# A change to a kernel

A Trainium2 kernel in raw Bass for eight cores. Each change is traced through the code before it is run; then its result is given, and at the end why.

## The inputs

From the reference program:

~~~python
kernel_name = 'mk_seq_postln_d1_jaxref_2048_ff2b0a'
def setup_inputs(seed: int = 0):
    np.random.seed(seed)
    _w = jnp.asarray
    def _L0_attn_setup():
        import jax, jax.numpy as jnp
        import numpy as np
        H = 16
        KVH = 4
        D = 128
        HID = 2048
        EPS = 1e-06
        GROUPS = H // KVH
        def elu_plus_one(x):
            return jax.nn.elu(x) + 1.0
        def _repeat_kv(x, b, s):
            x = x.reshape(b, s, KVH, 1, D)
            x = jnp.broadcast_to(x, (b, s, KVH, GROUPS, D))
            return x.reshape(b, s, H * D)
        def _split_heads(x, b, s, nh):
            return x.reshape(b, s, nh, D).transpose(0, 2, 1, 3)
        key = jax.random.key(seed)
        ks = jax.random.split(key, 8)
        s = 0.02
        return {'hidden_states': jax.random.normal(ks[0], (2, 4096, HID), jnp.float32), 'Wq': jax.random.normal(ks[1], (H * D, HID), jnp.float32) * s, 'bq': jnp.zeros((H * D,), jnp.float32), 'Wk': jax.random.normal(ks[2], (KVH * D, HID), jnp.float32) * s, 'bk': jnp.zeros((KVH * D,), jnp.float32), 'Wv': jax.random.normal(ks[3], (KVH * D, HID), jnp.float32) * s, 'bv': jnp.zeros((KVH * D,), jnp.float32), 'Wo': jax.random.normal(ks[4], (HID, H * D), jnp.float32) * s}
    _L0_attn_in = _L0_attn_setup()
    def _L0_ffn_setup():
        import jax, jax.numpy as jnp
        import numpy as np
        D_MODEL = 2048
        D_FF = 8192
        def absmean_quant(w):
            scale = jnp.mean(jnp.abs(w))
            mask = (jnp.abs(w) >= scale * 0.7).astype(w.dtype)
            return jnp.sign(w) * mask
        key = jax.random.key(seed)
        k_x, k_w1, k_w2 = jax.random.split(key, 3)
        x = jax.random.normal(k_x, (4, 4096, D_MODEL), dtype=jnp.float32)
        w1 = jax.random.normal(k_w1, (D_FF, D_MODEL), dtype=jnp.float32)
        b1 = jnp.zeros((D_FF,), dtype=jnp.float32)
        w2 = jax.random.normal(k_w2, (D_MODEL, D_FF), dtype=jnp.float32)
        b2 = jnp.zeros((D_MODEL,), dtype=jnp.float32)
        return {'x': x, 'w1': w1, 'b1': b1, 'w2': w2, 'b2': b2}
    _L0_ffn_in = _L0_ffn_setup()
    _d = {
        "L0_attn_hidden_states": _L0_attn_in["hidden_states"],
        "L0_attn_Wq": _L0_attn_in["Wq"],
        "L0_attn_bq": _L0_attn_in["bq"],
        "L0_attn_Wk": _L0_attn_in["Wk"],
        "L0_attn_bk": _L0_attn_in["bk"],
        "L0_attn_Wv": _L0_attn_in["Wv"],
        "L0_attn_bv": _L0_attn_in["bv"],
        "L0_attn_Wo": _L0_attn_in["Wo"],
        "L0_ffn_w1": _L0_ffn_in["w1"],
        "L0_ffn_b1": _L0_ffn_in["b1"],
        "L0_ffn_w2": _L0_ffn_in["w2"],
        "L0_ffn_b2": _L0_ffn_in["b2"],
    }
    _x0 = _d["L0_attn_hidden_states"]
    _d["L0_attn_hidden_states"] = jax.random.normal(jax.random.fold_in(jax.random.key(seed), 1), (4, 4096, 2048), dtype=_x0.dtype)
    del _x0
    return _d
~~~

## The kernel

This version passes the check below. Parts that the changes do not touch are left out, as marked.

~~~python
import contextlib
import numpy as np
import concourse.bass as bass
import concourse.mybir as mybir
from concourse.bass_utils import run_bass_kernel_spmd
F32 = mybir.dt.float32
BF16 = mybir.dt.bfloat16
FP8 = mybir.dt.float8e4
U8 = mybir.dt.uint8
I32 = mybir.dt.int32
U16 = mybir.dt.uint16
AF = mybir.ActivationFunctionType
# ... lines 13 to 21 left out
KB = 1024
# ... lines 23 to 28 left out
NW_WO = 20
NW_ATT = NW_KV + NW_Q
NW_FULL = NW_ATT + NW_WO
NW_HALF = 2 * (128 - NW_FULL)
NW_ALL = NW_FULL + NW_HALF
# ... lines 34 to 40 stand in the diff
    return range(upto(sc), upto(sc + 1))
def w_behind_q(n):
    return range(NW_KV + n // 2, NW_KV + (n + 1) // 2) if n < 2 * NW_Q else range(0)
def w_behind_wo(i):
    def upto(i):
        return min(NW_WO, (5 * i + 11) // 12)
    return range(NW_ATT + upto(i), NW_ATT + upto(i + 1))
def w_behind_u(u):
    n = THR2_QUAD - 2
# ... lines 50 to 53 left out
QORD += [(ic, t) for t in range(4) for ic in range(13, 16)]
ITEMS = [(0, 0), (0, 1), (1, 0), (1, 1), (0, 2), (0, 3), (1, 2), (1, 3)]
ITEMS += [(c, g) for c in range(2, NCH) for g in range(4)]
LAST = {c: ITEMS.index((c, 3)) for c in range(NCH)}
ENDS = {i: c for c, i in LAST.items()}
# ... lines 59 to 71 stand in the diff
def build_nc():
    nc = bass.Bass("TRN2", target_bir_lowering=False)
    es = contextlib.ExitStack()
    def din(name, shape):
        return nc.dram_tensor(name, shape, F32, kind="ExternalInput").ap()
# ... lines 77 to 85 left out
    bk = din("bk", [128, 512])
    bv = din("bv", [128, 512])
    b1 = din("b1", [128, 64])
    b2 = din("b2", [128, 2048])
    out = nc.dram_tensor("out", [2048, 2048], F32, kind="ExternalOutput").ap()
# ... lines 91 to 98 stand in the diff
    MA = nc.alloc_sbuf_tensor("MA", [128, 4096], F32)
    MB = nc.alloc_sbuf_tensor("MB", [128, 4096], F32)
    MC = nc.alloc_sbuf_tensor("MC", [128, 3072], F32)
    r1, r1f = R1.ap(), R1.bitcast(F32).ap()
# ... lines 103 to 109 stand in the diff
    r1i, r3i, rwi, mbi, mci = [t.bitcast(I32).ap() for t in (R1, R3, RW, MB, MC)]
    r1h, mch = R1.bitcast(U16).ap(), MC.bitcast(U16).ap()
    ident = nc.alloc_sbuf_tensor("ident", [128, 128], BF16).ap()
    KV = nc.alloc_sbuf_tensor("KV", [128, 1024], BF16)
    kvsb, ksrep = KV.ap()[:, 0:512], KV.ap()[:, 512:1024]
# ... lines 115 to 129 left out
    def x_oth(blk, dc):
        return r3[:, blk * 8192 + dc * 512: blk * 8192 + (dc + 1) * 512]
    def x_own(t, dc):
        return r1[:, t * 8192 + dc * 512: t * 8192 + (dc + 1) * 512]
    def x_quarter(blk, q):
        base = r3 if blk < 4 else r1
        o = (blk % 4) * 8192 + q * 2048
        return base[:, o:o + 2048]
    def wk_sb(dc):
        return rw[:, dc * 512:(dc + 1) * 512]
    def wv_sb(dc):
        return rw[:, 8192 + dc * 512: 8192 + (dc + 1) * 512]
    def stage(j):
        return maf[:, j * 2048:(j + 1) * 2048] if j < 2 else mbf[:, 0:2048]
# ... lines 144 to 147 left out
    b8t = mb8[:, 8 * KB:10 * KB]
    def kb1(sc):
        if sc < 8:
            return maf[:, (sc % 4) * 512:(sc % 4 + 1) * 512]
# ... lines 152 to 156 left out
    def sk_sb(sc):
        if sc < 8:
            return mab[:, 4096 + (sc % 4) * 512: 4096 + (sc % 4 + 1) * 512]
# ... lines 160 to 177 left out
    def attn(t, ic):
        return r3[:, t * 8192 + ic * 512: t * 8192 + (ic + 1) * 512]
    def attn_chunk(c, ic):
        o = (c // 4) * 8192 + ic * 512 + (c % 4) * 128
        return r3[:, o:o + 128]
    def x1T_chunk(c, half):
        v = r3.rearrange("p (t dc s) -> p t dc s", t=4, dc=16)
        return v[:, c // 4, half * 8:(half + 1) * 8, (c % 4) * 128:(c % 4 + 1) * 128]
    def wo_sb(ic, g):
        base, o = (rw, 0) if g < 2 else (r1, 0)
        o += ic * 1024 + (g % 2) * 512
        return base[:, o:o + 512]
    def wo_pair(half, pr):
        base, o = (rw, 0) if half == 0 else (r1, 0)
        return base[:, o + pr * 2048: o + (pr + 1) * 2048]
# ... lines 193 to 197 left out
    def w1q_sb(k):
        return mc8[:, (k % 4) * 2048:(k % 4 + 1) * 2048]
    def w2_tile(r):
        pair, k, i = r // 32, (r % 32) // 4, r % 4
        return w2h[2 * pair + i // 2, 2 * k + i % 2]
    pm1_u, pm1_i = mbu[:, 8 * KB:10 * KB], mbi[:, 2 * KB:2 * KB + 512]
    def pm2_u(r):
        return mcu[:, 8 * KB:10 * KB] if r % 2 == 0 else KV.bitcast(U8).ap()
    def pm2_i(r):
        return mci[:, 2 * KB:2 * KB + 512] if r % 2 == 0 else KV.bitcast(I32).ap()
    def w1q_u(k):
        return mcu[:, (k % 4) * 2048:(k % 4 + 1) * 2048]
    def w1q_i(k):
        return mci[:, (k % 4) * 512:(k % 4 + 1) * 512]
    def raw_at(k, i):
        if k == 0:
            return "mb", (8 + 2 * i) * KB
# ... lines 215 to 251 stand in the diff
    def dsum_u(j):
        return r1u[:, (60 + 2 * j) * KB:(62 + 2 * j) * KB]
    def dsum_i(j):
        return r1i[:, (15 + j // 2) * KB + (j % 2) * 512:(15 + j // 2) * KB + (j % 2) * 512 + 512]
    def dsum_8(j):
        return r18[:, (60 + 2 * j) * KB:(62 + 2 * j) * KB]
    def a_raw(x):
        return r1[:, (x % 4) * 4096:(x % 4 + 1) * 4096]
# ... lines 260 to 263 left out
    def a_25(x):
        o = 16384 + (x % 2) * 3072
        return r1[:, o:o + 2048]
    def a_1(x):
        o = 18432 + (x % 2) * 3072
        return r1[:, o:o + 1024]
# ... lines 270 to 281 left out
    def w_sum(j, i):
        o = (j % 2) * 5120 + i * 1024
        return rw8[:, o:o + 1024]
    def xblk(P, hf, th):
        o = (2 * P + th) * 8192 + hf * 4096
        return r3[:, o:o + 4096]
    def xsum(P, i):
        o = (P * 3 + i) * 4096
        return r1[:, o:o + 4096]
# ... lines 291 to 295 left out
    def hb_half(P, half):
        base, o = (rw, 13312) if P == 0 else (r1, 30720)
        return base[:, o + half * 1024: o + (half + 1) * 1024]
# ... lines 299 to 304 left out
    def sems(name, n):
        return [sem(f"{name}{i}") for i in range(n)]
    d_bq, d_b1, d_bk, d_bv, d_b2 = [sem(n) for n in ("d_bq", "d_b1", "d_bk", "d_bv", "d_b2")]
    d_wk, d_wv, d_x0, d_xq = sems("d_wk", 4), sems("d_wv", 4), sems("d_x0_", 4), sems("d_xq", 4)
    d_x = sems("d_x", 8)
    d_st = sems("d_st", 3)
    d_h = sems("d_h", 3)
    d_wq = sems("d_wq", 3)
    d_wo = sems("d_wo", 2)
    d_yi, d_y, d_x1 = sems("d_yi", 3), sems("d_y", 3), sems("d_x1_", 3)
    d_hs = sems("d_hs", 4)
# ... lines 316 to 322 stand in the diff
                         "t_cl", "t_m", "t_z")]
    (v_init, v_kb, v_sk, v_sv, v_kvev, v_m, v_sq, v_at, v_y, v_bn, v_ag, v_x1, v_xb, v_thr,
     v_b, v_w1, v_p2, v_c, v_bz, v_ln, v_lt, v_bs, v_q, v_wk, v_as, v_s, v_d) = [
        sem(n) for n in ("v_init", "v_kb", "v_sk", "v_sv", "v_kvev", "v_m", "v_sq", "v_at", "v_y",
                         "v_bn", "v_ag", "v_x1", "v_xb", "v_thr", "v_b", "v_w1", "v_p2", "v_c",
                         "v_bz", "v_ln", "v_lt", "v_bs", "v_q", "v_wk", "v_as", "v_s", "v_d")]
    a_e, a_abs, a_eq, a_l, a_r, a_x1T, a_ls, a_rs, a_h, a_c, a_ls2, a_rs2, a_n1, a_n2, a_cv = [
        sem(n) for n in ("a_e", "a_abs", "a_eq", "a_l", "a_r", "a_x1T", "a_ls", "a_rs", "a_h",
                         "a_c", "a_ls2", "a_rs2", "a_n1", "a_n2", "a_cv")]
    p_id, p_b2, p_bs, p_q, p_w1, p_w2, p_s = [
        sem(n) for n in ("p_id", "p_b2", "p_bs", "p_q", "p_w1", "p_w2", "p_s")]
    M1, M4, M5, M6, M7, M2, M3 = range(1, 8)
    def n_m(u, i):
        return 7 * (u - NU_CL) + i
# ... lines 337 to 350 left out
    def m_bank(u, i):
        return (n_m(u, i) - 1) % 8
    THR2_BANK = m_bank(THR2_QUAD, M7)
# ... lines 354 to 357 left out
    N_ST = [sum(w_slot(b) == j for b in range(NW_FULL)) for j in range(3)]
    def w_tile(i):
        return w1h[i] if i < 64 else w2h[(i - 64) // 16, (i - 64) % 16]
    def w_half(u):
        return w_tile(NW_FULL + u // 2)[:, (u % 2) * 1024:(u % 2 + 1) * 1024]
# ... lines 363 to 371 stand in the diff
        return 16 * (r // 2 + 1)
    def n_prod(n):
        return 4 if n in CLASSICAL else 7
    P_BASE = [sum(n_prod(m) for m in range(n)) for n in range(NQ2 + 1)]
    C_BASE = [sum(4 if m in CLASSICAL else 12 for m in range(n)) for n in range(NQ2 + 1)]
# ... lines 377 to 386 left out
        return C_BASE[n] + k
    STRASSEN_X = [x for x in range(64) if x // 4 not in CLASSICAL]
    def n_as(x, i):
        return 4 * STRASSEN_X.index(x) + i
    def n_bz(n):
# ... lines 392 to 399 stand in the diff
        return 3 * k + 2
    def n_s7(k):
        return 3 * k + 3
    def n_s3(k):
        return 24 + 2 * k + 1
    def n_s4(k):
        return 24 + 2 * k + 2
    D6, D7, D1 = 1, 2, 3
# ... lines 408 to 413 left out
    V6, V7, V3, V4, V1, V0R, V3R = range(1, 8)
    def n_cv(k, i):
        return 7 * k + i
    def cs_signal(k, i):
        return d_cs[(k % 2) * 4 + i]
    def n_cs(k):
        return 16 * (k // 2 + 1)
    def step(x):
        return divmod(x - X_CODE, 3)
    def p_tiles(x):
        k, ph = step(x)
        return range(32 + 4 * k + 2 * ph, 34 + 4 * k + 2 * ph) if 0 <= k < 8 and ph < 2 else range(0)
    def sync_program(e):
# ... lines 427 to 449 left out
        def load_w1(k):
            if k >= 2:
                e.wait_ge(v_w1, k - 1)
# ... lines 453 to 455 left out
        def load_half(u):
            if u < 2:
                e.wait_ge(a_abs, NW_FULL)
            elif u == 2:
# ... lines 460 to 467 left out
        def load_pre(r):
            if r == 0:
                e.wait_ge(a_abs, NW_ALL)
            elif r == 1:
                e.wait_ge(d_x1[2], 16 * 5)
            else:
                e.wait_ge(v_p2, r - 1)
# ... lines 475 to 514 stand in the diff
                e.dma_start(out=zs[2 * n + tt, :, 0:1024], in_=zrow(tt)[:, 0:1024]).then_inc(d_zs, 16)
        def prefill(n):
            p, t = n // 8, n % 8
            e.wait_ge(d_zs, 32 * n)
            e.wait_ge(v_bz, n_bz(n - 1))
            if n == 8:
                for i in range(4):
                    e.wait_ge(cs_signal(6, i), n_cs(6))
# ... lines 523 to 528 left out
        def load_a(x):
# ... lines 530 to 532 left out
            elif x % 4 == 0:
                e.wait_ge(d_hs[(n % 8) // 2], n_hs(31))
            if x < 3:
                e.wait_ge(t_m, n_m(62, M3))
            elif x == 3:
                e.wait_ge(t_m, n_m(63, M3))
# ... lines 539 to 541 left out
        for u in range(NU):
            for h in w_behind_u(u - 1) if u >= 1 else ():
                if h + 3 < NW_HALF:
                    load_half(h + 3)
            if u == PRE_U0 - 1:
                load_pre(0)
# ... lines 548 to 582 stand in the diff
                store_z(x // 4 - 1)
            if x % 4 == 0 and 2 <= x // 4 <= 9:
# ... lines 585 to 592 stand in the diff
            if q >= 1:
                e.dma_start(out=rw[:, q * 2048:(q + 1) * 2048], in_=wkh[q]).then_inc(d_wk[q], 16)
            e.dma_start(out=x_quarter(0, q), in_=xb[0, q]).then_inc(d_x0[q], 16)
        for q in range(4):
            e.dma_start(out=rw[:, 8192 + q * 2048: 8192 + (q + 1) * 2048],
# ... lines 598 to 600 left out
        e.affine_select(ident, ident, pattern=[[-1, 128]], compare_op=ALU.is_equal, fill=0.0,
                        base=0, channel_multiplier=1).then_inc(p_id)
# ... lines 603 to 637 left out
        def sum_block(j, i):
            a11, a12 = w_half_block(2 * j, 0), w_half_block(2 * j, 1)
            a21, a22 = w_half_block(2 * j + 1, 0), w_half_block(2 * j + 1, 1)
            if i == Q5:
                if j < 3:
                    e.wait_ge(v_w1, 2 * j + 1)
                else:
                    e.wait_ge(p_w1, n_w1(2 * j))
                if j >= 4:
                    e.wait_ge(t_m, n_m(2 * (j - 2) + 1, M3))
                e.tensor_tensor(w_sum(j, 0), a11, a12, ALU.add, saturate=False).then_inc(p_q)
            else:
                if i == Q1:
                    if j < 3:
                        e.wait_ge(v_w1, 2 * j + 2)
# ... lines 653 to 657 left out
        def join_w1(k):
            e.wait_ge(v_w1, k + 1)
            e.tensor_tensor(w1q_i(k), w1q_i(k), pm1_i, ALU.add).then_inc(p_w1)
        def join_w2(r):
            e.wait_ge(v_p2, r + 1)
            e.wait_ge(a_n2, r + 1)
# ... lines 664 to 670 stand in the diff
            j, P = u // 2, u % 2
            if j + 1 < 32:
                if j + 1 >= 3:
# ... lines 674 to 684 stand in the diff
            if i == D1:
                e.wait_ge(d_ds[0], 16 * (2 * k + 1))
            elif i == D6:
                e.wait_ge(p_w2, r0 + 4)
                if k == 0:
                    e.wait_ge(d_hs[2], n_hs(31))
                    e.wait_ge(d_hs[3], n_hs(31))
                else:
                    e.wait_ge(d_ds[0], 16 * 2 * k)
# ... lines 694 to 725 stand in the diff
            e.wait_ge(v_sv, sc + 1)
            for h in range(4):
                ins = e.matmul(PB[4 + h][:, 0:129], sk_sb(sc)[:, h * 128:(h + 1) * 128],
                               sv_sb(sc)[:, h * 129:(h + 1) * 129],
                               start=(sc == 0), stop=(sc == NSC - 1))
            ins.then_inc(t_kv)
        def quarter(blk, q, w, done):
            for c in range(4):
                if q == 0 and w is wv_sb:
                    e.wait_ge(v_kb, 4 * blk + c + 1)
                elif q == 0 and blk == 1:
# ... lines 737 to 819 left out
        def threshold(no, bank):
            e.wait_ge(v_thr, N_THR[no] + no + 2)
            e.matmul(PB[bank][:, 0:1], ones, thr[:, 6:7], start=True, stop=True).then_inc(t_thr)
        for i, (c, g) in enumerate(ITEMS):
# ... lines 824 to 826 left out
            elif i <= 3:
# ... lines 828 to 834 left out
            for ic in range(16):
                ins = e.matmul(PB[WO_BANK[i % 4]], attn_chunk(c, ic), wo_sb(ic, g),
                               start=(ic == 0), stop=(ic == 15))
            ins.then_inc(t_wo)
            if i < 2:
# ... lines 840 to 846 stand in the diff
            e.wait_ge(v_w1, 2 * j + 2)
            for o, (th, par) in enumerate(((0, 0), (0, 1), (1, 0), (1, 1))):
                if u == 0:
                    e.wait_ge(v_y, (60, 62, 63, 64)[o])
                    e.wait_ge(a_x1T, 16)
# ... lines 852 to 866 left out
        def product(u, i, w, x):
# ... lines 868 to 870 left out
            ins.then_inc(t_m)
        for u in range(NU_CL, NU):
# ... lines 873 to 880 left out
            elif u >= NU_CL + 2:
# ... lines 882 to 889 left out
            if u == THR2_QUAD:
# ... lines 891 to 905 left out
            if u == THR2_QUAD:
# ... lines 907 to 919 left out
            product(u, M3, w_half_block(2 * j, 0), xblk(P, 0, 1))
        def bank_free(n, i):
# ... lines 922 to 924 left out
            elif m == 0:
                e.wait_ge(v_q, n_q(62, VC22))
            elif m == 1:
                e.wait_ge(a_c, n_c(63, C1))
                e.wait_ge(v_q, n_q(63, VF2))
            elif m == 2:
                e.wait_ge(a_c, n_c(63, C4))
            elif m == 3:
                e.wait_ge(a_c, n_c(63, C5))
            else:
                e.wait_ge(v_q, n_q(63, (VH1, VF, VH2, VC22)[m - 4]))
        def b_ready(n, s, i):
            k = 2 * s + 1
# ... lines 938 to 953 stand in the diff
                    if s == 0:
                        bank_free(n, i)
                    for kk in range(2):
                        for fh in range(2):
                            for j in range(4):
                                b = kk * 2048 + fh * 1024 + j * 256 + tt * 128
                                ins = e.matmul(PB[z_bank(n, i)], a_raw(x)[:, b:b + 128],
                                               b_raw(2 * s + kk, 2 * o + fh)[:, j * 512:(j + 1) * 512],
# ... lines 962 to 964 left out
        def strassen(n, s):
            x = 4 * n + s
            for i in range(7):
# ... lines 968 to 970 left out
                if i == 0:
                    e.wait_ge(d_ha[x % 4], 16 * (x // 4 + 1))
                else:
                    a = (0, 0, 1, 2, 4, 0, 0)[i]
                    if a:
# ... lines 976 to 983 stand in the diff
                        both = kk * 1024 + j * 256
                        a = (a_raw(x)[:, raw + 1152:raw + 1280], a_raw(x)[:, raw:raw + 128],
                             a_25(x)[:, both:both + 128], a_1(x)[:, part:part + 128],
                             a_raw(x)[:, raw + 1024:raw + 1152], a_25(x)[:, both + 128:both + 256],
                             a_raw(x)[:, raw + 128:raw + 256])[i]
# ... lines 989 to 997 left out
    def vector_program(e):
        e.wait_ge(d_wk[0], 16)
        e.tensor_copy(rw[:, 0:2048], stage(0)).then_inc(v_wk)
# ... lines 1001 to 1015 left out
        def add_bk(sc, bank):
# ... lines 1017 to 1019 left out
            elif sc >= 10:
                e.wait_ge(v_sk, sc - 1)
            e.tensor_tensor(kb1(sc), PB[bank], bk1bc, ALU.add).then_inc(v_kb)
        def make_sk(sc):
# ... lines 1024 to 1027 left out
            elif sc >= 10:
                e.wait_ge(t_kv, sc - 1)
            e.scalar_tensor_tensor(sk_sb(sc), ek(sc), 1.0, kb1(sc), ALU.min, ALU.max).then_inc(v_sk)
        def make_sv(sc, bank):
# ... lines 1032 to 1034 left out
            elif sc >= 10:
# ... lines 1036 to 1070 left out
        def begin_threshold(no):
            b = N_THR[no] + no
            if no == 0:
# ... lines 1074 to 1084 left out
        def finish_threshold(no):
            b = N_THR[no] + no
            e.wait_ge(t_thr, no + 1)
            bank = 4 if no == 0 else THR2_BANK
            e.tensor_scalar(thr[:, 4:5], PB[bank][:, 0:1], C24, CBAR, ALU.mult, ALU.add).then_inc(v_thr)
            e.wait_ge(v_thr, b + 3)
            e.tensor_scalar(thr[:, 2 * no + 1:2 * no + 2], thr[:, 4:5], C07, TINY, ALU.mult,
                            ALU.max).then_inc(v_thr)
            e.wait_ge(v_thr, b + 4)
            e.tensor_scalar(thr[:, 2 * no:2 * no + 1], thr[:, 2 * no + 1:2 * no + 2], -1.0, None,
                            ALU.mult).then_inc(v_thr)
            e.wait_ge(v_thr, b + 5)
            if no == 1:
                e.tensor_scalar(thr[:, 5:6], thr[:, 3:4], -BELOW, None, ALU.mult).then_inc(v_thr)
        def ternary_w1(k):
            e.wait_ge(d_st[k % 2], w1_load_no(k))
            if k >= 1:
                e.wait_ge(v_w1, k)
# ... lines 1103 to 1106 left out
            e.scalar_tensor_tensor(w1q_sb(k), stage(k % 2), thr[:, 1:2], b8t,
                                   ALU.is_ge, ALU.subtract, saturate=False).then_inc(v_w1)
        def mask_w1(k):
# ... lines 1110 to 1112 left out
            else:
                e.wait_ge(t_m, n_m(2 * (k // 2 - 2) + 1, M3))
            e.tensor_scalar(w1q_u(k), stage(k % 2), thr[:, 0:1], BITS_N, ALU.is_le, ALU.mult)
            if k == 6:
                e.wait_ge(v_w1, 6)
            else:
                e.wait_ge(p_w1, n_w1(k - 1))
            e.tensor_scalar(pm1_u, stage(k % 2), thr[:, 1:2], BITS_P, ALU.is_ge, ALU.mult).then_inc(v_w1)
        def mask_w2(r):
            e.wait_ge(w2_signal(r), w2_load_no(r))
            if r >= 2:
                e.wait_ge(p_w2, r - 1)
            e.tensor_scalar(pm2_u(r), w2_stage(r), thr[:, 3:4], BITS_P if r < 32 else STEP,
                            ALU.is_ge, ALU.mult).then_inc(v_p2)
# ... lines 1127 to 1145 left out
        for i, (c, g) in enumerate(ITEMS):
# ... lines 1147 to 1153 left out
            if i < 2:
                normalise(62 + i)
            if i >= 1:
                bn_item(i - 1)
            if i - 2 in ENDS:
# ... lines 1159 to 1165 stand in the diff
        bn_item(63)
        finish_chunk(15)
        e.wait_ge(a_x1T, 16)
        e.tensor_tensor(xsum(0, 0), xblk(0, 0, 0), xblk(0, 1, 1), ALU.add).then_inc(v_bs)
        e.tensor_tensor(xsum(0, 2), xblk(0, 1, 0), xblk(0, 1, 1), ALU.add).then_inc(v_bs)
# ... lines 1171 to 1182 left out
        def sum_m3(u):
            e.wait_ge(t_m, n_m(u, M3))
            e.tensor_tensor(tq(u, 2), PB[m_bank(u, M3)], tq(u, 2), ALU.add).then_inc(v_q)
            e.wait_ge(v_q, n_q(u, VH2))
            e.tensor_tensor(tq(u, 0), PB[m_bank(u, M3)], tq(u, 0), ALU.add).then_inc(v_q)
        for u in range(NU_CL, NU):
# ... lines 1189 to 1193 left out
            if u == THR2_QUAD:
# ... lines 1195 to 1201 left out
            e.wait_ge(t_m, n_m(u, M6))
            e.tensor_tensor(tq(u, 0), PB[m_bank(u, M6)], tq(u, 0), ALU.add).then_inc(v_q)
            e.wait_ge(t_m, n_m(u, M7))
            e.wait_ge(v_q, n_q(u, VF2))
            e.tensor_tensor(tq(u, 3), PB[m_bank(u, M7)], tq(u, 3), ALU.add).then_inc(v_q)
            e.wait_ge(t_m, n_m(u, M2))
            e.tensor_tensor(tq(u, 1), PB[m_bank(u, M2)], tq(u, 1), ALU.add).then_inc(v_q)
            e.wait_ge(v_q, n_q(u, VH1))
# ... lines 1210 to 1221 stand in the diff
            if x - 2 in STRASSEN_X:
                e.wait_ge(t_z, T_BASE[x - 1])
            elif x == STRASSEN_X[0]:
                e.wait_ge(t_m, n_m(63, M3))
            e.tensor_tensor(a_25(x).rearrange("p (kk j t) -> p kk j t", kk=2, j=4), v[:, :, 0], v[:, :, 1],
                            ALU.add).then_inc(v_as)
            e.tensor_tensor(a_1(x).rearrange("p (kk j t) -> p kk j t", kk=2, j=4), a_part(x, 0, 0), a_part(x, 1, 1),
                            ALU.add).then_inc(v_as)
            e.wait_ge(v_as, n_as(x, 2))
            e.tensor_tensor(a_part(x, 0, 1), a_part(x, 0, 1), a_part(x, 0, 0), ALU.subtract).then_inc(v_as)
# ... lines 1232 to 1240 stand in the diff
            if k == 0:
                e.wait_ge(a_h, n_h(63, H22))
# ... lines 1243 to 1249 stand in the diff
            if k % 2 == 0:
                e.wait_ge(t_z, T_BASE[5 + k // 2])
            e.wait_ge(v_s, n_s7(7))
            e.tensor_tensor(b_raw(k, 2), b_raw(k, 2), b_raw(k, 3), ALU.subtract, saturate=False).then_inc(v_s)
            e.tensor_tensor(b_raw(k, 1), b_raw(k, 1), b_raw(k, 0), ALU.subtract, saturate=False).then_inc(v_s)
        def code_differences(k):
            r0 = 32 + 4 * k
            e.wait_ge(p_s, n_d(k, D7))
            e.scalar_tensor_tensor(w2_h(r0 + 2), w2_h(r0 + 2), OFFSET, w2_h(r0 + 3),
                                   ALU.add, ALU.subtract).then_inc(v_d)
            e.scalar_tensor_tensor(w2_h(r0 + 1), w2_h(r0 + 1), OFFSET, w2_h(r0),
                                   ALU.add, ALU.subtract).then_inc(v_d)
# ... lines 1262 to 1330 left out
        e.wait_ge(v_q, n_q(NU - 1, VC22))
        for x in range(64):
            n = x // 4
            if x + 1 in STRASSEN_X:
                a_sums(x + 1)
# ... lines 1336 to 1349 stand in the diff
            if x == 4:
                sum_raw(7)
# ... lines 1352 to 1364 stand in the diff
        normalise_z(15, 1)
    def scalar_program(e):
        def abs_tile(i):
            j = w_slot(i)
            e.wait_ge(d_st[j], N_W[i])
# ... lines 1370 to 1451 left out
                if u == 0 and o in (0, 3):
                    evict_x1T(14 if o == 0 else 15)
            for h in w_behind_u(u):
                abs_half(h)
        def neg_w2(r):
# ... lines 1457 to 1466 stand in the diff
            e.activation(w2_u(r), w2_8(r), AF.Relu, scale=BITS_N).then_inc(a_n2)
        def code_w2(r):
            k, i = (r - 32) // 4, r % 4
            e.wait_ge(w2_signal(r), w2_load_no(r))
            if k >= 2:
                e.wait_ge(cs_signal(k, i), n_cs(k - 2))
# ... lines 1473 to 1479 stand in the diff
        def value_of_sum(k, i):
            j = 1 if i == V7 else 0
            e.wait_ge(p_s, n_d(k, {V6: D6, V7: D7, V1: D1}[i]))
            e.activation(dsum_8(j), dsum_u(j), AF.Identity, bias=c_pair, scale=1.0 / STEP,
                         saturate=False).then_inc(a_cv)
        def value_of_difference(k, i):
            r = 32 + 4 * k + i
            e.wait_ge(v_d, n_d3(k) if i == 2 else n_d4(k))
            e.activation(w2_8(r), w2_u(r), AF.Identity, bias=c_pair, scale=1.0 / STEP,
                         saturate=False).then_inc(a_cv)
        def value_of_block(k, i):
            r = 32 + 4 * k + i
            e.wait_ge(p_s, n_d(k, D1))
            e.wait_ge(v_d, n_d4(k))
            e.activation(w2_8(r), w2_u(r), AF.Identity, bias=c_none, scale=1.0 / STEP,
                         saturate=False).then_inc(a_cv)
        def codes(x):
# ... lines 1497 to 1514 stand in the diff
                e.wait_ge(a_h, n_h(u - 2, H22))
            e.activation(tq(u, slot), PB[m_bank(u, i)], AF.Copy).then_inc(a_c)
        for u in range(NU_CL, NU):
            halves = list(w_behind_u(u))
            if u > NU_CL:
# ... lines 1520 to 1525 left out
                abs_half(h)
            copy_product(u, M4, C4, 1)
            copy_product(u, M5, C5, 2)
            if u > NU_CL:
                e.wait_ge(v_q, n_q(u - 1, VC22))
# ... lines 1531 to 1537 stand in the diff
            e.wait_ge(v_q, n_q(u, VF))
            gelu(u, 0, 0, tq(u, 3))
            e.wait_ge(v_q, n_q(u, VC21))
            gelu(u, 0, 1, tq(u, 1))
        store_hid(NU - 1, 0)
        e.wait_ge(v_q, n_q(NU - 1, VC12))
        gelu(NU - 1, 1, 0, tq(NU - 1, 2))
        e.wait_ge(v_q, n_q(NU - 1, VC22))
        gelu(NU - 1, 1, 1, tq(NU - 1, 0))
        store_hid(NU - 1, 1)
        def prefill_first():
# ... lines 1549 to 1556 stand in the diff
            e.wait_ge(d_out, 32 * (n - 8))
            for tt in range(2):
                c = 2 * (n % 8) + tt
                e.dma_start(out=zrow(tt)[:, 1024:2048], in_=x1s[c, :, 1024:2048]).then_inc(d_zp, 16)
                e.dma_start(out=zrow(tt)[:, 0:1024], in_=zs[c, :, 0:1024]).then_inc(d_zp, 16)
# ... lines 1562 to 1568 left out
            e.activation(lnv[:, tt:tt + 1], mv[:, 2 * tt + 1:2 * tt + 2], AF.Ln, bias=c_eps_ln).then_inc(a_ls2)
            e.wait_ge(a_ls2, t + 1)
            e.activation(rstd[:, tt:tt + 1], lnv[:, tt:tt + 1], AF.Exp, scale=-0.5).then_inc(a_rs2)
        def store_out(t):
            for o, m in ((0, 2048),) if t < 15 else ((0, 1024), (1024, 1024)):
# ... lines 1574 to 1583 stand in the diff
            rstd_z(2 * (n - 8) + 1)
            store_out(2 * (n - 8))
            store_out(2 * (n - 8) + 1)
            if n < 15:
                prefill_next(n + 1)
# ... lines 1589 to 1638 left out
~~~

## The check

Each version is built for the chip and then run in the instruction-level simulator with its race detector on. The run must end, and the outputs must be finite and agree with the reference within bounds. A version can fail by a data race, a semaphore race, a deadlock, NaN or inf, wrong values, a read of memory that it has not written, or a refusal by the build. The simulator fills memory that was never written with NaN and refuses most reads of bytes that still belong to an earlier tile. The race detector takes semaphore waits and drains, with what follows from them, as order. Queue order serves between TensorE's matmuls and transposes, except in the row-tile case below; on another engine it does not order a compute instruction's write after an earlier compute instruction's read, whatever the distance. It also counts as data races, when nothing orders them, two engines on one PSUM bank and 32-partition quadrant, reads included; two matmuls from different row tiles of one tiling mode into one bank and quadrant; and two Pool instructions in which different Q7 cores both read or both write the same 16 partitions, the cores being counted from each operand's start partition. A wait on an engine's compute instruction covers its earlier compute instructions. Most reads of SBUF or PSUM bytes last written under another tensor's name are refused, padding included.

## Change 1, to the kernel above

~~~diff
--- before.py
+++ after.py
@@ -34,7 +34,7 @@
 NW_COL2 = NW_ALL - 64
 NU = 64
 NU_CL = 4
-THR2_QUAD = 38
+THR2_QUAD = 32
 def w_behind_kv(sc):
     def upto(sc):
         return max(0, (sc - W_KV0) // 2) if sc <= 16 else 4 + (NW_KV - 4) * (sc - 16) // (NSC - 16)
@@ -59,13 +59,13 @@
 WO_BANK = [7, 1, 2, 0]
 CL_BANK = [[3, 1, 2, 0], [4, 7, 5, 6], [0, 1, 2, 3], [4, 5, 6, 7]]
 THR1_ITEM = 30
+THR1_PE = 33
 W1_PRE = 4
 PRE_ITEM = [48, 52, 56, 60]
-N_PRE = 26
-PRE_U0 = 38
+PRE_U0 = 32
 NQ2 = 16
 CLASSICAL = (0, 1)
-X_CODE = 6
+X_CODE = 5
 BITS_P, BITS_N = 56.0, 184.0
 STEP = 16.0
 OFFSET = float(0x2020)
@@ -91,8 +91,8 @@
     x1s = nc.dram_tensor("x1s", [16, 128, 2048], F32, kind="Internal").ap()
     hd = nc.dram_tensor("hd", [8, 128, 64 * 256], BF16, kind="Internal").ap()
     zs = nc.dram_tensor("zs", [16, 128, 2048], F32, kind="Internal").ap()
-    w2qd = nc.dram_tensor("w2qd", [64, 128, 2048], FP8, kind="Internal").ap()
-    w2sd = nc.dram_tensor("w2sd", [24, 128, 2048], FP8, kind="Internal").ap()
+    w2p0 = nc.dram_tensor("w2p0", [4, 128, 16 * KB], FP8, kind="Internal").ap()
+    w2p1 = nc.dram_tensor("w2p1", [8, 128, 14 * KB], FP8, kind="Internal").ap()
     R1 = nc.alloc_sbuf_tensor("R1", [128, 32768], BF16)
     R3 = nc.alloc_sbuf_tensor("R3", [128, 32768], BF16)
     RW = nc.alloc_sbuf_tensor("RW", [128, 16384], BF16)
@@ -103,7 +103,7 @@
     r3, r3f, r38 = R3.ap(), R3.bitcast(F32).ap(), R3.bitcast(FP8).ap()
     r18 = R1.bitcast(FP8).ap()
     rw, rwf, rw8 = RW.ap(), RW.bitcast(F32).ap(), RW.bitcast(FP8).ap()
-    maf, mab = MA.ap(), MA.bitcast(BF16).ap()
+    maf, mab, ma8 = MA.ap(), MA.bitcast(BF16).ap(), MA.bitcast(FP8).ap()
     mbf, mbb, mb8 = MB.ap(), MB.bitcast(BF16).ap(), MB.bitcast(FP8).ap()
     mcf, mcb, mc8 = MC.ap(), MC.bitcast(BF16).ap(), MC.bitcast(FP8).ap()
     r1u, r3u, rwu, mbu, mcu = [t.bitcast(U8).ap() for t in (R1, R3, RW, MB, MC)]
@@ -215,37 +215,43 @@
         if k == 2:
             return "mb", 2 * i * KB
         return "r3", (0, 16, 0, 24, 32, 40, 0, 8)[k] * KB + 2 * i * KB
-    def b_raw(k, i):
+    def b_raw(k, i, pair=0):
+        if pair == 1 and k == 0:
+            return ma8[:, 2 * i * KB:2 * (i + 1) * KB]
         base, o = raw_at(k, i)
-        return {"r3": r38, "mb": mb8, "r1": r18}[base][:, o:o + 2 * KB]
-    def b_s1(k):
+        return {"r3": r38, "mb": mb8}[base][:, o:o + 2 * KB]
+    def b_s1(k, pair=0):
+        if pair == 1 and k == 0:
+            return ma8[:, 12 * KB:14 * KB]
         return r38[:, (48 + 2 * k) * KB:(50 + 2 * k) * KB]
-    def b_s6(k):
-        return rw8[:, 2 * k * KB:2 * (k + 1) * KB]
-    def b_s7(k):
-        return rw8[:, (16 + 2 * k) * KB:(18 + 2 * k) * KB]
+    def b_s6(k, pair=0):
+        if pair == 1 and k == 0:
+            return ma8[:, 10 * KB:12 * KB]
+        return rw8[:, (4 * k + 2) * KB:(4 * k + 4) * KB]
+    def b_s7(k, pair=0):
+        if pair == 1 and k == 0:
+            return ma8[:, 8 * KB:10 * KB]
+        return rw8[:, 4 * k * KB:(4 * k + 2) * KB]
     def w2_stage(r):
-        if r < N_PRE:
+        if r < 32:
             return mbf[:, 0:2048] if r % 2 == 0 else r1f[:, 12288:14336]
         return maf[:, (r % 2) * 2048:(r % 2 + 1) * 2048]
     def w2_at(r):
-        if r < N_PRE:
+        if r < 32:
             return ("rw", 30 * KB) if r % 2 == 0 else ("r1", 56 * KB)
-        if r < 32:
-            return "r3", raw_at(r // 4, r % 4)[1]
         k, i = r // 4, r % 4
         if k % 2 == 1:
             return "mc", 2 * i * KB
         return "r1", (48, 50, 56, 58)[i] * KB
     def w2_u(r):
         base, o = w2_at(r)
-        return {"rw": rwu, "r1": r1u, "r3": r3u, "mc": mcu}[base][:, o:o + 2 * KB]
+        return {"rw": rwu, "r1": r1u, "mc": mcu}[base][:, o:o + 2 * KB]
     def w2_i(r):
         base, o = w2_at(r)
-        return {"rw": rwi, "r1": r1i, "r3": r3i, "mc": mci}[base][:, o // 4:o // 4 + 512]
+        return {"rw": rwi, "r1": r1i, "mc": mci}[base][:, o // 4:o // 4 + 512]
     def w2_8(r):
         base, o = w2_at(r)
-        return {"rw": rw8, "r1": r18, "r3": r38, "mc": mc8}[base][:, o:o + 2 * KB]
+        return {"rw": rw8, "r1": r18, "mc": mc8}[base][:, o:o + 2 * KB]
     def w2_h(r):
         base, o = w2_at(r)
         return {"r1": r1h, "mc": mch}[base][:, o // 2:o // 2 + 1024]
@@ -316,7 +322,7 @@
     d_ha = sems("d_ha", 4)
     d_w2f, d_t2 = sems("d_w2f", 4), sems("d_t2_", 2)
     d_cs, d_ds = sems("d_cs", 8), sems("d_ds", 2)
-    d_br, d_bs = sems("d_br", 4), sems("d_bs", 4)
+    d_br, d_bn, d_bs = sems("d_br", 4), sems("d_bn", 4), sems("d_bs", 4)
     d_zp, d_zs, d_out = sem("d_zp"), sem("d_zs"), sem("d_out")
     t_k, t_v, t_kv, t_q, t_n, t_qk, t_wo, t_tr, t_thr, t_cl, t_m, t_z = [
         sem(n) for n in ("t_k", "t_v", "t_kv", "t_q", "t_n", "t_qk", "t_wo", "t_tr", "t_thr",
@@ -363,9 +369,9 @@
     def w1_load_no(k):
         return 16 * (N_ST[k % 2] + k // 2 + 1)
     def w2_signal(r):
-        return d_w2f[r % 2] if r < N_PRE else d_w2f[2 + r % 2]
+        return d_w2f[r % 2] if r < 32 else d_w2f[2 + r % 2]
     def w2_load_no(r):
-        return 16 * ((r if r < N_PRE else r - N_PRE) // 2 + 1)
+        return 16 * (r % 32 // 2 + 1)
     def n_w1(k):
         return k - 5
     def n_t2(r):
@@ -392,8 +398,8 @@
         return 4 * (n + 1)
     def n_zp(n):
         return 32 * (n + 1) if n < 8 else 256 + 64 * (n - 7)
-    def n_br(pair, s):
-        return (48, 32, 16, 16)[s] + pair * (32, 32, 16, 16)[s]
+    def n_br(s):
+        return (48, 32, 16, 32)[s]
     def n_s1(k):
         return 3 * k + 1
     def n_s6(k):
@@ -475,40 +481,39 @@
                 e.wait_ge(a_n2, r - 1)
             e.dma_start(out=w2_stage(r), in_=w2_tile(r)).then_inc(w2_signal(r), 16)
         def load_w2(r):
-            if r < N_PRE + 2:
-                e.wait_ge(v_w1, 63 + r - N_PRE)
+            if r < 34:
+                e.wait_ge(v_w1, 63 + r - 32)
             else:
                 e.wait_ge(v_p2, r - 1)
                 e.wait_ge(a_n1, r - 1)
             e.dma_start(out=w2_stage(r), in_=w2_tile(r)).then_inc(w2_signal(r), 16)
-        def load_raw(pair, a, b):
-            k, i = (a % 32) // 4, a % 4
-            base, o = raw_at(k, i)
-            n = (b - a) * 2 * KB
-            e.dma_start(out={"r3": r38, "mb": mb8}[base][:, o:o + n].rearrange("p (r f) -> p r f", f=2048),
-                        in_=w2qd[a:b].rearrange("r p f -> p r f")).then_inc(d_br[(a % 32) // 8], 16)
         def spilled(b):
             for j in range(2):
                 e.wait_ge(d_t2[j], n_t2(b - 2 + j) if (b - 2) % 2 == j else n_t2(b - 1))
-        def load_sum(q, base, o, no):
-            a = 8 * no + 2 * q
-            e.dma_start(out=base[:, o:o + 4 * KB].rearrange("p (r f) -> p r f", f=2048),
-                        in_=w2sd[a:a + 2].rearrange("r p f -> p r f")).then_inc(d_bs[q], 16)
-        def load_group(q):
-            for k in (2 * q, 2 * q + 1):
-                for i in range(4):
-                    e.wait_ge(cs_signal(k, i), n_cs(k))
-            a = 32 + 8 * q
-            if q < 2:
-                load_raw(1, a, a + 4)
-                load_raw(1, a + 4, a + 8)
-            else:
-                load_raw(1, a, a + 8)
-            e.wait_ge(d_ds[0], 16 * (4 * q + 4))
-            e.wait_ge(d_ds[1], 16 * (2 * q + 2))
-            load_sum(q, r38, (48 + 4 * q) * KB, 0)
-            load_sum(q, rw8, (16 + 4 * q) * KB, 2)
-            load_sum(q, rw8, 4 * q * KB, 1)
+        def load_raw(a, b):
+            base, o = raw_at(a // 4, a % 4)
+            n = (b - a) * 2 * KB
+            c = (a % 8) * 2 * KB
+            e.dma_start(out={"r3": r38, "mb": mb8}[base][:, o:o + n], in_=w2p0[a // 8, :, c:c + n]).then_inc(
+                d_br[a // 8], 16)
+        def load_next(k):
+            for i in range(4):
+                e.wait_ge(cs_signal(k, i), n_cs(k))
+            e.wait_ge(d_ds[0], 16 * (2 * k + 2))
+            e.wait_ge(d_ds[1], 16 * (k + 1))
+            if k == 0:
+                e.wait_ge(v_p2, 64)
+                e.wait_ge(a_n1, 64)
+                e.dma_start(out=ma8[:, 0:14 * KB], in_=w2p1[0]).then_inc(d_bn[0], 16)
+                return
+            base, o = raw_at(k, 0)
+            e.dma_start(out={"r3": r38, "mb": mb8}[base][:, o:o + 8 * KB], in_=w2p1[k, :, 0:8 * KB]).then_inc(
+                d_bn[k // 2], 16)
+        def load_next_sums(k):
+            e.dma_start(out=r38[:, (48 + 2 * k) * KB:(50 + 2 * k) * KB],
+                        in_=w2p1[k, :, 12 * KB:14 * KB]).then_inc(d_bs[k // 2], 16)
+            e.dma_start(out=rw8[:, 4 * k * KB:4 * (k + 1) * KB],
+                        in_=w2p1[k, :, 8 * KB:12 * KB]).then_inc(d_bs[k // 2], 16)
         def store_z(n):
             e.wait_ge(v_c, C_BASE[n + 1])
             for tt in range(2):
@@ -548,35 +553,33 @@
                 load_pre(1)
             if 1 <= u <= 59:
                 load_w1(4 + u)
-            if 2 <= u + 2 - PRE_U0 < N_PRE:
+            if 2 <= u + 2 - PRE_U0 < 32:
                 load_pre(u + 2 - PRE_U0)
             if u == 50:
                 spilled(4)
-                load_raw(0, 1, 4)
+                load_raw(1, 4)
             if u >= 62:
-                load_w2(N_PRE + u - 62)
+                load_w2(32 + u - 62)
         load_a(0)
         e.wait_ge(p_w1, n_w1(63))
-        load_raw(0, 0, 1)
+        load_raw(0, 1)
         spilled(8)
-        load_raw(0, 4, 8)
+        load_raw(4, 8)
         load_a(1)
-        e.wait_ge(v_p2, N_PRE - 1)
-        e.wait_ge(a_n1, N_PRE - 1)
+        e.wait_ge(v_p2, 31)
+        e.wait_ge(a_n1, 31)
+        spilled(12)
+        load_raw(8, 12)
         spilled(16)
-        load_raw(0, 8, 12)
-        load_raw(0, 12, 16)
+        load_raw(12, 16)
+        spilled(28)
+        load_raw(24, 28)
         load_a(2)
         e.wait_ge(t_m, n_m(63, M3))
-        spilled(24)
-        load_raw(0, 16, 24)
-        load_w2(28)
-        load_w2(29)
+        load_raw(16, 24)
         load_a(3)
-        spilled(N_PRE)
-        load_raw(0, 24, 26)
-        load_w2(30)
-        load_w2(31)
+        spilled(32)
+        load_raw(28, 32)
         for x in range(4, 64):
             load_a(x)
             if x % 4 == 3 and 1 <= x // 4 <= 8:
@@ -585,8 +588,15 @@
                 prefill(x // 4 - 1)
             for r in p_tiles(x - 1):
                 load_w2(r)
+            if x == 31:
+                load_next(0)
             if 32 <= x < 36:
-                load_group(x - 32)
+                for k in (2 * x - 64, 2 * x - 63):
+                    if k >= 1:
+                        load_next(k)
+                for k in (2 * x - 64, 2 * x - 63):
+                    if k >= 1:
+                        load_next_sums(k)
         e.wait_ge(d_out, 16 * 17)
     def gpsimd_program(e):
         for q in range(4):
@@ -664,7 +674,8 @@
             e.tensor_tensor(w2_i(r), w2_i(r), pm2_i(r), ALU.add).then_inc(p_w2)
         def store_w2(r):
             e.wait_ge(p_w2, r + 1)
-            e.dma_start(out=w2qd[r], in_=w2_8(r)).then_inc(d_t2[r % 2], 16)
+            o = (r % 8) * 2 * KB
+            e.dma_start(out=w2p0[r // 8, :, o:o + 2 * KB], in_=w2_8(r)).then_inc(d_t2[r % 2], 16)
         for i in (Q5, Q1, Q6, Q7, Q2):
             sum_block(2, i)
         for u in range(NU_CL, NU):
@@ -674,11 +685,9 @@
                     join_w1(2 * (j + 1) + P)
                 for i in (Q5,) if P == 0 else (Q1, Q6, Q7, Q2):
                     sum_block(j + 1, i)
-            if 0 <= u - PRE_U0 < N_PRE:
+            if u >= PRE_U0:
                 join_w2(u - PRE_U0)
                 store_w2(u - PRE_U0)
-        for r in range(N_PRE, 32):
-            join_w2(r)
         def code_sum(k, i, a, b):
             j = 1 if i == D7 else 0
             r0 = 32 + 4 * k
@@ -694,32 +703,32 @@
             elif k >= 1:
                 e.wait_ge(d_ds[1], 16 * k)
             e.tensor_tensor(dsum_i(j), w2_i(r0 + a), w2_i(r0 + b), ALU.add).then_inc(p_s)
-        def store_sum(k, i, no):
+        def store_sum(k, i, o):
             e.wait_ge(a_cv, n_cv(k, i))
             j = 1 if i == V7 else 0
-            e.dma_start(out=w2sd[8 * no + k], in_=dsum_8(j)).then_inc(d_ds[j], 16)
+            e.dma_start(out=w2p1[k, :, o * KB:(o + 2) * KB], in_=dsum_8(j)).then_inc(d_ds[j], 16)
         def store_block(k, i, cv):
             e.wait_ge(a_cv, n_cv(k, cv))
-            r = 32 + 4 * k + i
-            e.dma_start(out=w2qd[r], in_=w2_8(r)).then_inc(cs_signal(k, i), 16)
-        for x in range(X_CODE, X_CODE + 27):
+            e.dma_start(out=w2p1[k, :, 2 * i * KB:2 * (i + 1) * KB],
+                        in_=w2_8(32 + 4 * k + i)).then_inc(cs_signal(k, i), 16)
+        for x in range(X_CODE, X_CODE + 26):
             k, ph = step(x)
             for r in p_tiles(x):
                 join_w2(r)
             if ph == 0 and k >= 1:
-                store_sum(k - 1, V6, 1)
-                store_sum(k - 1, V7, 2)
-            if ph == 1 and k >= 1:
+                code_sum(k - 1, D1, 0, 3)
                 store_block(k - 1, 2, V3)
                 store_block(k - 1, 1, V4)
-                code_sum(k - 1, D1, 0, 3)
-            if ph == 2 and k >= 1:
-                store_sum(k - 1, V1, 0)
+                store_sum(k - 1, V1, 12)
+            if ph == 1 and k < 8:
+                code_sum(k, D6, 0, 2)
+                code_sum(k, D7, 1, 3)
+            if ph == 1 and k >= 1:
                 store_block(k - 1, 0, V0R)
                 store_block(k - 1, 3, V3R)
-            if ph == 2 and k < 8:
-                code_sum(k, D6, 0, 2)
-                code_sum(k, D7, 1, 3)
+            if ph == 2:
+                store_sum(k, V6, 10)
+                store_sum(k, V7, 8)
     def tensor_program(e):
         def kv_products(sc):
             e.wait_ge(v_sk, sc + 1)
@@ -840,7 +849,7 @@
                 qkv(62 + i)
             if i - 5 in ENDS:
                 transposes(ENDS[i - 5])
-            if i == THR1_ITEM:
+            if i == THR1_PE:
                 threshold(0, 4)
         for u in range(NU_CL):
             j, P = u // 2, u % 2
@@ -938,16 +947,14 @@
             if n == 2 and i in (0, 1, 3, 4, 6):
                 e.wait_ge(v_s, {0: n_s4, 1: n_s3, 3: n_s1, 4: n_s7, 6: n_s6}[i](k))
             if n == 8 and i == 0:
-                e.wait_ge(d_br[s], n_br(1, s))
+                e.wait_ge(d_bn[s], 32)
             if n == 8 and i == 3:
-                e.wait_ge(d_bs[s], 48)
+                e.wait_ge(d_bs[s], 32 if s == 0 else 64)
         def classical(n, s):
             x = 4 * n + s
             e.wait_ge(d_ha[x % 4], 16 * (x // 4 + 1))
             if n == 0:
-                e.wait_ge(d_br[s], n_br(0, s))
-            if n == 0 and s == 3:
-                e.wait_ge(p_w2, 32)
+                e.wait_ge(d_br[s], n_br(s))
             for tt in range(2):
                 for o in range(2):
                     i = 2 * tt + o
@@ -976,8 +983,9 @@
                         e.wait_ge(v_as, n_as(x, a))
                 for kk in range(2):
                     k = 2 * s + kk
-                    w = (lambda: b_raw(k, 1), lambda: b_raw(k, 2), lambda: b_raw(k, 3), lambda: b_s1(k),
-                         lambda: b_s7(k), lambda: b_raw(k, 0), lambda: b_s6(k))[i]()
+                    p = n // 8
+                    w = (b_raw(k, 1, p), b_raw(k, 2, p), b_raw(k, 3, p), b_s1(k, p),
+                         b_s7(k, p), b_raw(k, 0, p), b_s6(k, p))[i]
                     for j in range(4):
                         raw = kk * 2048 + j * 256
                         part = kk * 512 + j * 128
@@ -1159,7 +1167,7 @@
                 finish_chunk(ENDS[i - 2])
             if i == THR1_ITEM - 2:
                 begin_threshold(0)
-            if i == THR1_ITEM + 1:
+            if i == THR1_PE + 1:
                 finish_threshold(0)
             if i in PRE_ITEM:
                 ternary_w1(PRE_ITEM.index(i))
@@ -1210,12 +1218,9 @@
             e.tensor_tensor(tq(u, 0), tq(u, 0), PB[m_bank(u, M2)], ALU.subtract).then_inc(v_q)
             if u == THR2_QUAD - 1:
                 begin_threshold(1)
-            if 0 <= u - PRE_U0 < N_PRE:
+            if u >= PRE_U0:
                 mask_w2(u - PRE_U0)
-            if u == 63:
-                mask_w2(26)
         sum_m3(NU - 1)
-        mask_w2(27)
         def a_sums(x):
             e.wait_ge(d_ha[x % 4], 16 * (x // 4 + 1))
             v = a_view(x)
@@ -1232,9 +1237,7 @@
             e.tensor_tensor(a_part(x, 1, 0), a_part(x, 1, 0), a_part(x, 1, 1), ALU.subtract).then_inc(v_as)
         def sum_raw(k):
             if k % 2 == 0:
-                e.wait_ge(d_br[k // 2], n_br(0, k // 2))
-            if k >= 6:
-                e.wait_ge(p_w2, 4 * k + 4)
+                e.wait_ge(d_br[k // 2], n_br(k // 2))
             if k == 0:
                 e.wait_ge(t_m, n_m(63, M3))
             e.tensor_tensor(b_s1(k), b_raw(k, 0), b_raw(k, 3), ALU.add, saturate=False).then_inc(v_s)
@@ -1243,7 +1246,7 @@
                 for h in range(2):
                     e.wait_ge(d_hs[h], n_hs(31))
             if k == 7:
-                e.wait_ge(d_t2[0], n_t2(N_PRE - 2))
+                e.wait_ge(d_t2[0], n_t2(30))
             e.tensor_tensor(b_s6(k), b_raw(k, 0), b_raw(k, 2), ALU.add, saturate=False).then_inc(v_s)
             e.tensor_tensor(b_s7(k), b_raw(k, 1), b_raw(k, 3), ALU.add, saturate=False).then_inc(v_s)
         def sum_in_place(k):
@@ -1336,14 +1339,9 @@
             if x % 4 == 0 and n >= 9:
                 normalise_z(n - 1, 0)
                 normalise_z(n - 1, 1)
-            for k, a, b in ((0, 28, 30), (1, 30, 32), (2, 32, 32)) if x == 0 else ():
-                sum_raw(k)
-                for r in range(a, b):
-                    mask_w2(r)
-            if 1 <= x < 3:
+            if x < 3:
+                sum_raw(2 * x)
                 sum_raw(2 * x + 1)
-                if x == 1:
-                    sum_raw(4)
             if x == 3:
                 post_classical(0)
                 sum_raw(6)
@@ -1352,13 +1350,13 @@
             if 5 <= x < 9:
                 sum_in_place(2 * (x - 5))
                 sum_in_place(2 * (x - 5) + 1)
+            k, ph = step(x)
+            if ph == 0 and 1 <= k <= 8:
+                code_differences(k - 1)
             for r in p_tiles(x):
                 mask_w2(r)
             if x == 7:
                 post_classical(1)
-            k, ph = step(x)
-            if ph == 0 and 1 <= k <= 8:
-                code_differences(k - 1)
             if x >= 8 and x % 4 == 3:
                 post_strassen(n)
         normalise_z(15, 0)
@@ -1457,10 +1455,8 @@
             e.wait_ge(w2_signal(r), w2_load_no(r))
             if r == 0:
                 e.wait_ge(v_thr, N_THR[2])
-            if 2 <= r < N_PRE:
+            if r >= 2:
                 e.wait_ge(d_t2[r % 2], n_t2(r - 2))
-            if r == N_PRE:
-                e.wait_ge(t_m, n_m(62, M3))
             e.activation(w2_8(r), w2_stage(r), AF.Sign, bias=thr[:, 5:6], scale=-1.0,
                          saturate=False).then_inc(a_n1)
             e.wait_ge(a_n1, r + 1)
@@ -1473,7 +1469,7 @@
             elif r == 32:
                 e.wait_ge(t_m, n_m(63, M3))
                 e.wait_ge(v_p2, 32)
-                e.wait_ge(d_t2[1], n_t2(N_PRE - 1))
+                e.wait_ge(d_t2[1], n_t2(31))
             e.activation(w2_8(r), w2_stage(r), AF.Sign, bias=thr[:, 3:4], saturate=False).then_inc(a_n1)
             e.wait_ge(a_n1, r + 1)
             e.activation(w2_u(r), w2_8(r), AF.Relu, scale=STEP).then_inc(a_n2)
@@ -1497,18 +1493,16 @@
             k, ph = step(x)
             for r in p_tiles(x):
                 code_w2(r)
-            if not 1 <= k <= 8:
-                return
-            if ph == 0:
-                value_of_sum(k - 1, V6)
-                value_of_sum(k - 1, V7)
-            elif ph == 1:
+            if ph == 0 and k >= 1:
                 value_of_difference(k - 1, 2)
                 value_of_difference(k - 1, 1)
-            else:
                 value_of_sum(k - 1, V1)
+            elif ph == 1 and k >= 1:
                 value_of_block(k - 1, 0)
                 value_of_block(k - 1, 3)
+            elif ph == 2:
+                value_of_sum(k, V6)
+                value_of_sum(k, V7)
         def copy_product(u, i, k, slot):
             e.wait_ge(t_m, n_m(u, i))
             if u >= NU_CL + 2:
@@ -1531,7 +1525,7 @@
                 gelu(u - 1, 1, 1, tq(u - 1, 0))
             for h in halves[1:]:
                 abs_half(h)
-            if 0 <= u - PRE_U0 < N_PRE:
+            if u >= PRE_U0:
                 neg_w2(u - PRE_U0)
             if u > NU_CL:
                 store_hid(u - 1, 1)
@@ -1549,8 +1543,8 @@
             for j in range(3):
                 e.wait_ge(d_x1[j], 16 * (6 if j == 0 else 5))
             e.wait_ge(t_m, n_m(63, M3))
-            e.wait_ge(v_p2, N_PRE)
-            e.wait_ge(a_n1, N_PRE)
+            e.wait_ge(v_p2, 32)
+            e.wait_ge(a_n1, 32)
             for tt in range(2):
                 e.dma_start(out=zrow(tt)[:, 0:1024], in_=x1s[tt, :, 0:1024]).then_inc(d_zp, 16)
         def prefill_next(n):
@@ -1574,10 +1568,8 @@
                 e.wait_ge(v_ln, t + 1 + o // 1024)
                 e.dma_start(out=out[t * 128:(t + 1) * 128, o:o + m],
                             in_=zrow(t % 2)[:, o:o + m]).then_inc(d_out, 16)
-        for r in range(N_PRE, 32):
-            neg_w2(r)
         prefill_first()
-        for x in range(X_CODE, X_CODE + 27):
+        for x in range(X_CODE, X_CODE + 26):
             codes(x)
         for n in range(8, 16):
             rstd_z(2 * (n - 8))
~~~

### Trace

1. Hunks, in order.
 - THR2_QUAD 38→32; PRE_U0 38→32; N_PRE removed; X_CODE 6→5; THR1_PE=33 splits threshold 0's matmul and finish from its begin.
 - DRAM `w2qd`, `w2sd` become `w2p0` (4×16 KB rows) and `w2p1` (8×14 KB rows); `ma8` is an FP8 view of MA.
 - `b_raw`, `b_s1`, `b_s6`, `b_s7` take a pair; pair 1 with k=0 lives in MA 0–14 KB; RW is interleaved as s7, s6 per k.
 - `w2_stage`, `w2_at`, `w2_signal`, `w2_load_no` split at r=32.
 - `d_bn` is new; `n_br` loses its pair.
 - Sync: `load_raw`, `load_next`, `load_next_sums`; the reload sequence; `load_w2(32 + u - 62)`.
 - Gpsimd: stores to the new arrays; code steps regrouped over 26 trips.
 - Tensor: new waits in `b_ready` and `classical`.
 - Vector: 32 masks in the u loop; `sum_raw` two per x; `code_differences` before the masks.
 - Scalar: 32 `neg_w2`; `codes` regrouped; `prefill_first` limits become 32.

2. Pre-tiles. The u loop gives r = u−32, so r=0..31 over u=32..63. `load_pre(u + 2 - PRE_U0)` covers r=2..31 at u=32..61. The r=31 load waits `v_p2`≥30, which mask 29 meets at vector u=61. Each `neg_w2(r)`, r≥2, waits `d_t2[r%2]`≥n_t2(r−2), so two stores never share a running count. This part holds.

3. First reload. d_br[0] gets (1,4), (0,1), (4,8) = 48; d_br[1] gets (8,12), (12,16) = 32; d_br[2] gets one DMA = 16; d_br[3] gets two = 32. `n_br` is (48,32,16,32), so the totals match. Tiles 8–11 go to MB 0–8 KB, the even pre-stage; the last even reader is r=30, closed by `v_p2`≥31 and `a_n1`≥31. Tiles 4–7, 12–15 and 24–27 lie in R3 0–32 KB, after `load_a(0)`'s wait on `t_m` n_m(62, M3). Tiles 16–23 lie in R3 32–48 KB, after n_m(63, M3).

4. Do the RW sums meet the last pre store? s6(7) is RW 30–32 KB, where even r sits; `e.wait_ge(d_t2[0], n_t2(30))` closes it. s7(7) is 28–30 KB, inside the half-block 26–30 KB, whose stores `d_hs[h]` are awaited at k=0. The order of `sum_raw` stays 0..7, so n_s1 = 3k+1 keeps its meaning.

5. Code steps. x=5..30 gives step numbers 0..25. The last is k=8, ph=1, which stores blocks 0 and 3 of k=7. ph=2 with k=8 is never reached, so `value_of_sum(8, …)` does not occur. w2p1 offsets are raw 0–8, s7 8–10, s6 10–12, s1 12–14 KB, agreeing with the MA views and with `load_next_sums`. The d_bn totals are 32 for each pair of k; d_bs is 32 for s=0 (k=1 only) and 64 otherwise. These agree.

6. Which DMAs fill the MA stage for r≥32? In the u loop, `if u >= 62: load_w2(32 + u - 62)` issues r=32 at u=62 and r=33 at u=63. Each ends in `then_inc(w2_signal(r), 16)`, so d_w2f[2] and d_w2f[3] each get 16.
 The x loop still has `for r in p_tiles(x - 1): load_w2(r)`. `p_tiles` takes `divmod(x - X_CODE, 3)` with X_CODE=5.
 - x=4: step(3) = (−1, 1), none.
 - x=5: step(4) = (−1, 2), none.
 - x=6: step(5) = (0, 0), range(32, 34).
 Tiles 32 and 33 are therefore loaded again. Before the change, u=62, 63 loaded 26 and 27, later lines loaded 28–31, and the x loop began with 32, so each tile was loaded once.

7. Does the second load wait for the first one's readers? `load_w2` with r<34 takes the branch `e.wait_ge(v_w1, 63 + r - 32)`, giving 63 and 64. Those were already met for the first call. It waits on neither `v_p2`≥33 nor `a_n1`≥33.
 The destination is `maf[:, 0:2048]` for r=32. Its readers are `mask_w2(32)` on Vector at x=5 and the Sign in `code_w2(32)` on Scalar, both released by w2_load_no(32) = 16, which the first DMA alone supplies.
 Could something earlier on sync stand in? The reload waits cover pre-tiles (`v_p2`≥31, `spilled(32)`) and `t_m`. The interior of `load_a` is partly left out; its printed waits concern hid stores, earlier products and A slots, none of which depends on mask 32. store_z first comes at x=7, after this point. No printed line orders the rewrite after those reads.

8. Are the two DMAs at least ordered with each other? Sync never waits on d_w2f between them. The Trainium skill's DMA page says that two DMAs through the same engine or queue are not ordered, and that only the completion semaphore orders them. So no wait on `d_w2f` orders the pair of writes to MA. That the bytes are identical does not make an ordering.

9. Follow the count onward. d_w2f[2] reaches 32 after the repeated load of 32, while w2_load_no(34) = 16·(2//2+1) = 32. `mask_w2(34)` and `code_w2(34)` can therefore pass on the duplicate while tile 34's own DMA is still writing the same 8 KB. The same slip of one load holds to the end: r=62 waits 256, but the fill for r=62 brings 272. Each later tile is read one DMA early. Values could be wrong as well, and increments from two loads can meet one wait, but both come from the same repeated DMA. Extra increments only loosen waits, so they cause no deadlock.

10. Remaining places. `load_next(0)` writes MA 0–14 KB after `v_p2`≥64 and `a_n1`≥64, at sync x=31; it is ordered after the last stage readers by those counts. THR1_PE moves the matmul and its finish together, 33 and 34.

11. Forecast. The fault that leads is the repeated `load_w2(32)` and `load_w2(33)` at x=6, rewriting MA with no wait on their readers. It is present on every schedule. The mismatched counts (a possible semaphore race, then stale codes) rank behind it. The expected failure is a data race on MA.

Verdict before the run: it fails with a data race (chance of passing: 4 in 100).

### Result

The version failed with a data race.

~~~text
RaceCondition: Single-core race (core 0)
WRITE(MA) without proper synchronization with prior op READ(MA) which is Activation instruction #1101, but this WRITE is only synchronized with Activation instructions through #1091. The current op is SDMA packets on HWDGE queue of SP (qSPDynamicHW) engines 0,1,2,3,4,5,6,7,8,9,10,11,12,13,14,15 (#304 on engine 0).
Prior Instruction I-8729 : ACT Activation out=[dt.float8e4@R1_set+49152:[[65536, 128], [1, 2048]]] in=[dt.float32@MA_set:[[4096, 128], [1, 2048]], dt.float32@thr_set+3:[[8, 128], [1, 1]], 1, 0] func=ActivationFunctionType.Sign  update:S[a_n1]++1
Current Instruction I-692 :  SP DMACopy out=[dt.float32@MA_set:[[4096, 128], [1, 2048]]] in=[dt.float32@w2h_set+8388608:[[2048, 128], [1, 2048]]] queue=qSPDynamicHW mode=Copy oob_is_err=True cce_op=AluOpType.bypass single_packet=False ant_dge_precooked=True  update:S[d_w2f2]+=16
~~~

## Trying a fix

Steps 6 and 7 found it: prior Activation #1101 (I-8729) is the Sign of `code_w2(32)`, writing R1 at 49152, and current I-692 is the repeated `load_w2(32)` into MA, ordered only through #1091. Each tile needs one load, so the x loop must start at 34.

~~~diff
--- before.py
+++ after.py
@@ -588,5 +588,6 @@
                 prefill(x // 4 - 1)
             for r in p_tiles(x - 1):
-                load_w2(r)
+                if r >= 34:
+                    load_w2(r)
             if x == 31:
                 load_next(0)
~~~

Tiles 32 and 33 keep their loads at u=62 and 63; tile 34 loads at x=7 after `v_p2` and `a_n1` reach 33. The count for tile 34 is again 32, and 256 for tile 62, so no stage is read early. No wait is added, and 62 and 63 load at x=28, before `load_next(0)`. The remaining risk is a second fault in the regrouped code steps or the reload, which the first stop may have hidden; the printed counts agree there. Chance of passing: 77 in 100.

The patched version passed the check.

The run confirms the cause, and the patch cures the fault: each of tiles 32 to 63 has one load, and the counts match again. No wait is added, and the early loads at u=62 and 63 stay. The patched version was not run on a chip. "the x loop must start at 34" is too strong: cutting the two early loads would also leave one load per tile. No other place needs mending by the printed code.

## Why change 1 failed

The deciding rule is the check's: a DMA's write to bytes that another engine reads must be ordered after that read by waits, directly or through what follows from them. For r<34 `load_w2` waits only on `v_w1`, which is enough only for the first fill of each stage half.

Before the change that branch, `if r < N_PRE + 2`, served tiles 26 and 27 alone, each loaded once; every later load waited on `v_p2` and `a_n1`.

A chip could be harmed too (not run). The rewritten bytes equal the old ones. By the code, though, the extra increment takes d_w2f[2] to 32 = w2_load_no(34), so tile 34 can be masked and coded before its own DMA lands.

The trace in hindsight. The forecast was right. Step 6 decided it, finding `range(32, 34)` again at x=6; step 7 showed that the wait on `v_w1` does not cover the readers, and the message names that very Sign. Both hold. The totals 48, 32, 16, 32 for `d_br`, the 26 code trips ending at k=8, ph=1, and the 17 even loads, hence 272 against 256, stand when recounted.

Step 7 leaned partly on the unprinted interior of `load_a`; the result settles that no line there orders the Sign before the rewrite. Step 9 named a further fault, the slipped count. The run does not show it, and the patched version does not have it, since the second loads are gone.

To carry over. When a change shifts a loop's start constant and also moves prefetches, list which tile each load call fetches. Here the second fetch of a tile rewrote its stage without waiting for the readers, and put every later load count one DMA ahead.
